# A change to a kernel

A Trainium2 kernel in raw Bass. Each change is traced through the code before it is run; then its result is given, and at the end why.

## The inputs

From the reference program:

~~~python
kernel_name = 'mk_adj_ffn_d2_adj_r2_054f98'
~~~

The reference program's inputs, by name, type and shape:

~~~text
x: float32 [64, 128, 128]
adj: int32 [64, 128, 128]
L0_gnn_W: float32 [128, 128]
L0_gnn_a: float32 [256]
L0_ffn_router_w1: float32 [128, 64]
L0_ffn_router_b1: float32 [64]
L0_ffn_router_w2: float32 [64, 6]
L0_ffn_router_b2: float32 [6]
L0_ffn_expert_w1: float32 [6, 128, 128]
L0_ffn_expert_b1: float32 [6, 128]
L0_ffn_expert_w2: float32 [6, 128, 128]
L0_ffn_expert_b2: float32 [6, 128]
L0_ffn_expert_w3: float32 [6, 128, 128]
L0_ffn_expert_b3: float32 [6, 128]
L1_gnn_W: float32 [128, 128]
L1_gnn_a: float32 [256, 1]
L1_ffn_Wr: float32 [128, 8]
L1_ffn_br: float32 [8]
L1_ffn_W1: float32 [8, 128, 256]
L1_ffn_b1: float32 [8, 256]
L1_ffn_W2: float32 [8, 256, 128]
L1_ffn_b2: float32 [8, 128]
L1_ffn_gamma: float32 [128]
L1_ffn_beta: float32 [128]
~~~

## The kernel

This version passes the check below. Parts that the changes do not touch are left out, as marked.

~~~python
import concourse.bass as bass
from concourse import mybir
F32 = mybir.dt.float32
F32R = mybir.dt.float32r
BF16 = mybir.dt.bfloat16
I32 = mybir.dt.int32
U32 = mybir.dt.uint32
ALU = mybir.AluOpType
ACT = mybir.ActivationFunctionType
AX = mybir.AxisListType.X
P = 128
NG = 64
GG = 4
N = NG // GG
GW = GG * P
E0 = 6
RH = 64
# ... lines 18 to 33 left out
LEAD = {"norm0": 3, "attn0": 2, "route": 1, "experts": 0, "attn1": -1, "pool": -2}
# ... lines 35 to 45 left out
def norm_stage(nc, name):
# ... lines 47 to 59 left out
    st["xn_ready"] = nc.alloc_semaphore(name + "_xn_ready")
# ... lines 61 to 71 left out
def norm_root(st, p, eps, minus_half, g, rstd_used):
    p.wait_ge(st["var_ready"], g + 1)
    p.tensor_tensor(st["vare"][:, :], st["mv"][:, :, 1], eps[:, :], ALU.add).then_inc(st["vare_ready"], 1)
    p.wait_ge(st["vare_ready"], g + 1)
    need(p, rstd_used, g)
    p.tensor_tensor(st["rstd"][:, :], st["vare"][:, :], minus_half[:, :], ALU.pow).then_inc(st["rstd_ready"], 1)
# ... lines 78 to 83 left out
def norm_apply_act(st, a, dst, src, g):
    a.wait_ge(st["shift_step"], 2 * g + 2)
    for t in range(GG):
        last = a.activation(dst(t), src(t), ACT.Identity, bias=st["shift"][:, t:t + 1],
                            scale=st["rstd"][:, t:t + 1])
    last.then_inc(st["xn_ready"], 1)
def norm_apply(st, v, dst, src, g):
# ... lines 91 to 94 left out
    last.then_inc(st["xn_ready"], 1)
def attn_stage(nc, name, bank, parts):
# ... lines 97 to 99 left out
    def sem(what):
        return nc.alloc_semaphore(name + "_" + what)
# ... lines 102 to 140 left out
    st["x_ready"] = sem("x_ready")
# ... lines 142 to 186 left out
def attn_act_rows(st, a, g):
    a.wait_ge(st["rows_done"], g + 1)
    need(a, st["z_done"], g)
    a.activation(st["rows"][:, :], st["bank"].bitcast(BF16)[:, 0:P], ACT.Copy).then_inc(st["rows_ready"], 1)
def attn_act_z(st, a, g):
    a.wait_ge(st["z_done"], g + 1)
    need(a, st["x_ready"], g)
    a.activation(st["lk"][:, :], st["bank"][:, :], ACT.Copy).then_inc(st["z_ready"], 1)
def attn_act_exp(st, a, g):
# ... lines 196 to 198 left out
    for t in range(GG):
        s = slice(t * P, (t + 1) * P)
        last = a.activation(st["pr"][:, s], st["lk"][:, s], ACT.Exp, bias=st["nm"][:, t:t + 1])
    last.then_inc(st["pr_ready"], 1)
def attn_act_prT(st, a, g):
    a.wait_ge(st["prT_done"], g + 1)
    need(a, st["x_ready"], g)
    a.activation(st["prT"][:, :], st["bank"][:, :], ACT.Copy).then_inc(st["prT_ready"], 1)
def attn_act_elu(st, a, g):
# ... lines 208 to 210 left out
    a.activation(st["lk"][:, :], st["lk"][:, :], ACT.Relu, bias=1.0, scale=-1.0).then_inc(st["yneg_ready"], 1)
# ... lines 212 to 237 left out
def attn_dve_negative(st, v, x, const_ready, g):
# ... lines 239 to 241 left out
    v.tensor_tensor(x[:, cols(g)], st["prT"][:, :], st["lk"][:, :], ALU.subtract).then_inc(st["x_ready"], 1)
# ... lines 243 to 252 left out
def attn_pool_negative(st, p, x, const_ready, g):
# ... lines 254 to 257 left out
    p.tensor_tensor(x[:, cols(g)], st["prT"][:, :], st["lk"][:, :], ALU.subtract).then_inc(st["x_ready"], 1)
def build(nc, A, out):
    def sb(name, shape, dt=F32):
        return nc.alloc_sbuf_tensor(name, shape, dt)
    def sem(name):
        return nc.alloc_semaphore(name)
    bank = [nc.alloc_psum_tensor("bank%d" % b, [P, GW], F32)[:, :] for b in range(4)]
    wide = nc.alloc_psum_tensor("wide", [P, 4 * GW], F32)
    bank += [wide[:, b * GW:(b + 1) * GW] for b in range(4)]
    b_h2, b_h1, b_out, b_pool, b_at0, b_parts, b_at1, b_misc = bank
# ... lines 268 to 272 left out
    late_z = [b_h2[:, lane[0]], b_out[:, lane[1]]]
    late_parts = [b_at0[:, 0:2 * STRIDE].rearrange("p (t c) -> p t c", t=2),
                  b_misc[:, 0:2 * STRIDE].rearrange("p (t c) -> p t c", t=2)]
# ... lines 276 to 285 left out
    minus_half = sb("minus_half", [P, GG])
    minus_one = sb("minus_one", [P, GG])
    eps = sb("eps", [P, GG])
# ... lines 289 to 292 left out
    at0 = attn_stage(nc, "at0", b_at0, at0_parts)
    at1 = attn_stage(nc, "at1", b_at1, at1_parts)
    rn = norm_stage(nc, "route")
# ... lines 296 to 298 left out
    xnTh = sb("xnTh", [P, 2, GW], F32R)
    xnTl = sb("xnTl", [P, 2, GW], F32R)
    rw1h = sb("rw1h", [P, RH], F32R)
    rw1l = sb("rw1l", [P, RH], F32R)
    rb1 = sb("rb1", [RH, 1])
    rh = sb("rh", [RH + 1, GW])
    rw2 = sb("rw2", [RH + 1, E0])
# ... lines 306 to 309 left out
    w2 = sb("w2", [P, E0, P])
    w3 = sb("w3", [P, E0, P])
    b1 = sb("b1", [P, E0])
    b2 = sb("b2", [P, E0])
# ... lines 314 to 361 left out
    hid = [at0["lk"], at0["pr"], p_xn, w2[:, 0:GG, :].rearrange("p a d -> p (a d)")]
# ... lines 363 to 371 left out
    small_loaded = sem("small_loaded")
# ... lines 373 to 389 left out
    xnTh_ready = sem("xnTh_ready")
    xnTl_ready = sem("xnTl_ready")
    rh_done = sem("rh_done")
    rh_ready = sem("rh_ready")
# ... lines 394 to 440 left out
    def rounds(eng, body, end=N - 4):
        for i in range(-3, 3):
            body(i, i)
        with eng.Fori(3, end, 2) as i:
            body(i, 3)
            body(i + 1, 4)
        for i in range(end + 1, N + 2):
            body(i, i)
    def chosen(engine, first, count):
        return nc.values_load_multi_w_load_instructions(
            gidx[0:1, bass.ds(first * 2, 2 * count)], engines=(engine,), min_val=0, max_val=E1 - 1,
            skip_runtime_bounds_check_because="clamped to these bounds where gidx is written")[1]
    def live(stage, i0, shift=0):
        return 0 <= i0 + LEAD[stage] + shift < N
    def last(i0):
        return i0 == N - 1 - LEAD["pool"]
    def newest(i, i0, stage):
        lead = LEAD[stage] + 1
# ... lines 459 to 461 left out
    with nc.Block() as block:
        @block.sync
        def _(sp):
            xg = A["x"].rearrange("(g t) p d -> g p t d", t=GG)
            ag = A["adj"].rearrange("(g t) p d -> g p t d", t=GG)
            def load_late():
                w2d = A["L1_ffn_W2"].rearrange("e (c f) d -> f e c d", c=FC)
                for c in range(FC):
                    sp.dma_start(W2[:, :, c * P:(c + 1) * P], w2d[:, :, c, :]).then_inc(late_loaded, 16)
                with nc.allow_non_contiguous_dma(reason="bias columns, once"):
                    for c in range(FC):
                        sp.dma_start(b1col[:, c, :], A["L1_ffn_b1"][:, c * P:(c + 1) * P].rearrange("e p -> p e"))\
                            .then_inc(late_loaded, 16)
                sp.dma_start(b2e[:, :], A["L1_ffn_b2"]).then_inc(late_loaded, 16)
                sp.dma_start(wr[:, :], A["L1_ffn_Wr"]).then_inc(late_loaded, 16)
                sp.dma_start(br[:, :], A["L1_ffn_br"].partition_broadcast(NG)).then_inc(late_loaded, 16)
                sp.dma_start(gamma[:, :], A["L1_ffn_gamma"].partition_broadcast(P)).then_inc(late_loaded, 16)
                sp.dma_start(beta[:, :], A["L1_ffn_beta"].partition_broadcast(P)).then_inc(late_loaded, 16)
# ... lines 480 to 495 left out
            sp.dma_start(at0["w"][:, 0:P], A["L0_gnn_W"]).then_inc(early_loaded, 16)
            sp.dma_start(at1["w"][:, 0:P], A["L1_gnn_W"]).then_inc(early_loaded, 16)
            def weights(g, par, ahead):
                settle(sp, const_ready)
                sp.wait_ge(wrow_ready, g + 1)
                sp.dma_start(w_dram[par].rearrange("e (t p) -> (e t) p", p=P), wrow[0:KW, :]).then_inc(w_stored, 16)
                settle(sp, const_ready)
                sp.wait_ge(w_stored, 16 * g + 16)
                for e in range(E0):
                    if e == 4:
                        ahead()
                    settle(sp, const_ready)
                    need(sp, h2w_ready, (g - 1) * E0 + e + 1)
                    sp.dma_start(wide_w[:, e, :], w_dram[par, e].partition_broadcast(P)).then_inc(w_loaded[e], 16)
            load(0, -1)
            load(1, 1)
            sp.wait_ge(b3_zero, 1)
# ... lines 513 to 518 stand in the diff
                    if i0 >= 1 - LEAD["norm0"] and live("norm0", i0, 1):
                        load(i + 4, i0 % 2)
                if live("route", i0):
                    weights(i + 1, (i0 + 1) % 2, ahead)
                else:
                    ahead()
            rounds(sp, body, N - 6)
            sp.wait_ge(h2w_ready, N * E0)
            sp.dma_start(w1r, A["L1_ffn_W1"].rearrange("e d f -> d e f")).then_inc(w1_resident, 16)
            def load_w1(g, par, first=0, count=GG):
                picked = chosen(mybir.EngineType.SP, GG * g + first, count)
                for t in range(first, first + count):
                    slot = GG * par + t
                    need(sp, up_done, GG * g + t + 1 - SLOT)
                    for k in range(2):
                        sp.dma_start(w1c[:, slot, k, :], A["L1_ffn_W1"][bass.ds(picked[2 * (t - first) + k], 1)]
# ... lines 535 to 555 left out
        def _(p):
# ... lines 557 to 566 left out
            p.memset(minus_half[:, :], -0.5).then_inc(const_ready, 1)
            p.memset(eps[:, :], EPS).then_inc(const_ready, 1)
# ... lines 569 to 578 left out
                p.affine_select(out=spread[:, :, :, :].rearrange("p w t d -> p (w t) d"),
                                in_=spread[:, :, :, :].rearrange("p w t d -> p (w t) d"),
                                compare_op=ALU.not_equal, fill=1.0, base=-q,
                                pattern=[[-16, 2 * GG], [0, P]], channel_multiplier=1).then_inc(spread_step, 1)
            def later_constants():
                p.memset(level[:, :, :], JUST_BELOW).then_inc(const_step, 1)
                p.memset(tilemark[:, :, :], 0.0).then_inc(const_step, 1)
                p.memset(wgt[:, :, :], 0.0).then_inc(const_step, 1)
                p.wait_ge(const_step, 6)
                p.affine_select(out=level[:, :, :], in_=level[:, :, :], compare_op=ALU.is_gt, fill=0.0, base=0,
                                pattern=[[1, E0], [-1, E0]], channel_multiplier=0).then_inc(level_ready, 1)
                p.affine_select(out=tilemark[:, :, :], in_=tilemark[:, :, :], compare_op=ALU.not_equal, fill=1.0,
                                base=0, pattern=[[-1, GG], [-GG, P // GG]], channel_multiplier=1)\
                    .then_inc(const_step, 1)
            def expert_numbers():
# ... lines 594 to 603 stand in the diff
                    attn_pool_split(at0, p, zero, N)
                if live("attn1", i0, -1) and not last(i0):
                    attn_pool_negative(at1, p, x, const_ready, i - 2)
                if live("attn1", i0) and i0 != N:
                    attn_pool_split(at1, p, zero, i - 1)
                if last(i0):
                    norm_root(rn, p, eps, minus_half, N, rn["xn_ready"])
                    p.wait_ge(rn["rstd_ready"], N + 1)
                    p.tensor_tensor(rn["shift0"][:, :], rn["mv"][:, :, 0], rn["rstd"][:, :], ALU.mult)\
                        .then_inc(rn["shift_step"], 1)
                    p.wait_ge(rn["shift_step"], 1)
                    p.tensor_tensor(rn["shift"][:, :], rn["shift0"][:, :], minus_one[:, :], ALU.mult)\
                        .then_inc(rn["shift_step"], 1)
                    p.tensor_copy(rstd3[:, (N - 1) * GG:N * GG], rn["rstd"][:, :])
                elif live("pool", i0):
                    g = i - 2
                    norm_root(pn, p, eps, minus_half, g, pn["xn_ready"])
                    norm_shift(pn, p, minus_one, g)
                    p.tensor_copy(rstd3[:, bass.ds(g * GG, GG)], pn["rstd"][:, :])
                if live("norm0", i0):
                    norm_root(at0["norm"], p, eps, minus_half, i + 3, at0["wh_ready"])
                if live("route", i0, 1) and i0 != -LEAD["route"]:
                    norm_root(rn, p, eps, minus_half, i + 2, rn["xn_ready"])
                if i0 == -LEAD["norm0"]:
                    later_constants()
                if i0 == 1 - LEAD["norm0"]:
# ... lines 630 to 633 left out
            def group(g, g0, par):
                if g0 > 1:
                    finish(g - 2, par)
                if g0 > 0:
                    norm_root(fn, p, eps, minus_half, g - 1, fn["xn_ready"])
# ... lines 639 to 642 left out
            def finish(g, par):
                p.wait_ge(fn["xn_ready"], g + 1)
# ... lines 645 to 649 left out
            with p.Fori(4, N - 1, 2) as g:
                group(g, 4, 0)
                group(g + 1, 5, 1)
            finish(N - 2, 0)
            norm_root(fn, p, eps, minus_half, N - 1, fn["xn_ready"])
        @block.scalar
        def _(a):
            with nc.allow_non_contiguous_dma(reason="bias columns, once"):
                a.dma_start(at0["a"][:, :], A["L0_gnn_a"].rearrange("(t p) -> p t", p=P)).then_inc(early_loaded, 16)
                a.dma_start(at1["a"][:, :], A["L1_gnn_a"].rearrange("(t p) a -> p (t a)", p=P))\
                    .then_inc(early_loaded, 16)
                a.dma_start(rb1[:, :], A["L0_ffn_router_b1"].unsqueeze(1)).then_inc(small_loaded, 16)
                a.dma_start(rw2[0:RH, :], A["L0_ffn_router_w2"]).then_inc(small_loaded, 16)
                a.dma_start(rw2[RH:RH + 1, :], A["L0_ffn_router_b2"].unsqueeze(0)).then_inc(small_loaded, 16)
                a.dma_start(b1[:, :], A["L0_ffn_expert_b1"].rearrange("e p -> p e")).then_inc(small_loaded, 16)
# ... lines 665 to 675 stand in the diff
                a.wait_ge(l2_done, n + 1)
                need(a, h2w_ready, n - 1)
                a.activation(h2[:, e % 2, :], b_h2[:, :], ACT.Relu, bias=b2[:, e:e + 1]).then_inc(h2_ready, 1)
            def relu1(n, e):
                a.wait_ge(l1_done, n + 1)
                a.activation(h1[:, e % 2, :], b_h1[:, :], ACT.Relu, bias=b1[:, e:e + 1]).then_inc(h1_ready, 1)
            def x_tile(g):
                return lambda t: x[:, bass.ds(g * GW + t * P, P)]
            def buf_tile(buf):
                return lambda t: buf[:, t * P:(t + 1) * P]
            def pooled(g):
                a.wait_ge(p_xnT_done, g + 1)
                for t in range(GG):
                    m = bass.ds(g * GG + t, 1)
                    last = a.activation(xnT3[:, bass.ds(g * GW + t * P, P)], b_pool[:, t * P:(t + 1) * P],
                                        ACT.Copy, accum_out=msum[:, m])
                last.then_inc(xnT3_ready, 1)
            def late_attention():
# ... lines 694 to 698 left out
                a.activation(at0["rows"][:, :], b_out.bitcast(BF16)[:, 0:P], ACT.Copy).then_inc(at0["rows_ready"], 1)
                for q in range(2):
                    a.wait_ge(at0["z_done"], N + 1 + q)
                    need(a, at0["x_ready"], N)
                    a.activation(at0["lk"][:, lane[q]], late_z[q], ACT.Copy).then_inc(at0["z_ready"], 1)
                for q in range(2):
                    a.wait_ge(at0["lk_ready"], N + 1 + q)
                    a.wait_ge(at0["nm_ready"], N + 1 + q)
                    for t in range(2 * q, 2 * q + 2):
                        c = slice(t * P, (t + 1) * P)
                        last_t = a.activation(at0["pr"][:, c], at0["lk"][:, c], ACT.Exp, bias=at0["nm"][:, t:t + 1])
# ... lines 710 to 713 left out
                for q in range(2):
# ... lines 715 to 717 left out
                    a.activation(at0["lk"][:, lane[q]], at0["lk"][:, lane[q]], ACT.Relu, bias=1.0, scale=-1.0)\
                        .then_inc(at0["yneg_ready"], 1)
            def body(i, i0):
                if i0 == N:
                    late_attention()
                if i0 >= N:
                    return
                run = live("experts", i0)
                if i0 == -LEAD["route"]:
                    a.wait_ge(small_loaded, SMALL)
                    a.wait_ge(split_step, 5)
                attn0, attn1, route, pool = (live(k, i0) for k in ("attn0", "attn1", "route", "pool"))
                n = i * E0
                if run and i0 > 0:
                    relu2(n, 0)
                if live("attn1", i0, -1):
# ... lines 734 to 773 stand in the diff
                    a.wait_ge(route_step, ROUTE * (i + 1) + 2)
                    a.activation(pe0[:, :, :], lgd[:, :, :], ACT.Exp).then_inc(pe0_ready, 1)
                if i0 == -LEAD["route"]:
                    route_exp()
# ... lines 778 to 784 stand in the diff
                    route_exp()
                if attn1:
                    attn_act_rows(at1, a, i - 1)
                if route:
                    a.wait_ge(route_step, ROUTE * (i + 1) + 5)
                    a.activation(pq[:, :, :], pd[:, :, :], ACT.Exp).then_inc(pq_ready, 1)
                if pool:
                    need(a, p_xnT_done, i - 2)
                    norm_apply_act(pn, a, buf_tile(p_xn), x_tile(i - 2), i - 2)
                if run:
                    relu2(n + 4, 4)
# ... lines 796 to 802 stand in the diff
                    relu1(n + 5, 5)
                if attn1:
                    attn_act_z(at1, a, i - 1)
                if pool:
                    pooled(i - 2)
                if live("attn0", i0, 1):
                    attn_act_xT(at0, a, i + 3)
# ... lines 810 to 815 stand in the diff
                if attn1:
                    attn_act_exp(at1, a, i - 1)
                if route:
                    g = i + 1
                    a.wait_ge(wrow_ready, g + 1)
                    need(a, l2_done, (g - 1) * E0 + 3)
                    a.activation(wrows[:, :], wrow[:, :], ACT.Copy).then_inc(wrow_high, 1)
                if i0 == -LEAD["route"]:
                    relu2(1, 1)
            rounds(a, body)
            a.wait_ge(msum_done, 2)
            a.activation(msum[:, NG - 2 * GG:NG], b_pool[:, 0:2 * GG], ACT.Copy).then_inc(msum_ready, 1)
            a.wait_ge(head_dve, 2)
            a.activation(hd[:, 3, :], hd[:, 0, :], ACT.Exp, bias=hd[:, 2, 0:1]).then_inc(head_act, 1)
# ... lines 830 to 839 left out
            def gelus(m, t, experts):
                a.wait_ge(up_done, m + 1)
                need(a, down_done, m - 3)
                for j in range(2 * FC):
                    k, c = j // FC, j % FC
                    s = slice(j * P, (j + 1) * P)
                    last = a.activation(hid[t][:, s], up_bank[t][:, s], ACT.Gelu,
                                        bias=b1col[:, c, bass.ds(experts[k], 1)])
# ... lines 848 to 854 left out
            def group(g, g0, par):
                picked = chosen(mybir.EngineType.Activation, GG * g, GG)
                if g0 == 0:
# ... lines 858 to 862 left out
                    a.activation(hd[:, 10, 2:4], eps[0:NG, 0:2], ACT.Gelu)
# ... lines 864 to 885 left out
        def _(v):
# ... lines 887 to 895 left out
            def split_w1():
                v.wait_ge(raw_loaded, RAW)
                v.memset(rh[RH:RH + 1, :], 1.0).then_inc(split_step, 1)
                raw = h1[:, :, :].rearrange("p a f -> p (a f)")[:, 0:E0 * P]
                v.tensor_copy(w1h[:, :], raw).then_inc(split_step, 1)
                v.tensor_copy(rw1h[:, :], h2[:, 0, 0:RH]).then_inc(split_step, 1)
                v.wait_ge(split_step, 3)
                v.tensor_tensor(w1l[:, :], raw, w1h[:, :].bitcast(F32), ALU.subtract).then_inc(split_step, 1)
                v.tensor_tensor(rw1l[:, :], h2[:, 0, 0:RH], rw1h[:, :].bitcast(F32), ALU.subtract)\
                    .then_inc(split_step, 1)
            def split_b3():
                v.wait_ge(small_loaded, SMALL)
                v.wait_ge(const_step, 7)
                v.wait_ge(level_ready, 1)
                v.tensor_reduce(rowtile[:, :], tilemark[:, :, :], AX, ALU.max).then_inc(split_step, 1)
                v.tensor_copy(b3h[:, :], b3[:, :]).then_inc(split_step, 1)
# ... lines 912 to 918 stand in the diff
            def x_tile(g):
                return lambda t: x[:, bass.ds(g * GW + t * P, P)]
            def buf_tile(buf):
                return lambda t: buf[:, t * P:(t + 1) * P]
            def make_mask(g, par):
                v.wait_ge(adj_loaded, 16 * g + 16)
                v.tensor_scalar(mask[:, cols(g)], adj_in[:, par, :], 0.0, MASKED, ALU.is_le, ALU.mult)\
                    .then_inc(mask_ready, 1)
            def weigh(n, g, e):
                v.wait_ge(h2_ready, n + 1)
                v.wait_ge(w_loaded[e], 16 * g + 16)
                need(v, l3_done, n - 1)
                v.tensor_tensor(h2w[:, e % 2, :], h2[:, e % 2, :], wide_w[:, e, :], ALU.mult).then_inc(h2w_ready, 1)
            def route_first(g):
                base = ROUTE * g
                v.wait_ge(lg_done, g + 1)
                lg = b_misc[:, 0:GG * E0].rearrange("p (t e) -> p t e", t=GG)
# ... lines 936 to 980 left out
            def weight_rows(g):
# ... lines 982 to 985 left out
                v.tensor_copy(wrow[:, :], b_misc[0:KB, 0:P]).then_inc(wrow_ready, 1)
            def weight_low(g):
                v.wait_ge(wrow_high, g + 1)
                low = slice(32, 32 + KW)
                v.tensor_tensor(wrows[low, :], wrow[low, :], wrows[low, :].bitcast(F32), ALU.subtract)\
                    .then_inc(wrow_low, 1)
            def measure(st, g, source_ready, value, src=None):
                settle(v, const_ready)
                v.wait_ge(source_ready, value)
                need(v, st["var_ready"], g)
                norm_measure(st, v, src or x_tile(g), g, st["xn_ready"] if st in (rn, pn) else st["rstd_ready"])
            def late_attention():
                v.wait_ge(l3_done, N * E0)
                v.wait_ge(at1["x_ready"], N - 2)
                v.tensor_tensor(xe[:, 1 - N % 2, :], b_out[:, :], x[:, cols(N - 1)], ALU.add).then_inc(x_experts_ready, 1)
                measure(at1["norm"], N - 1, x_experts_ready, N, lambda t: xe[:, 1 - N % 2, t * P:(t + 1) * P])
# ... lines 1002 to 1018 left out
                measure(pn, N - 2, at1["x_ready"], N - 1)
# ... lines 1020 to 1031 left out
                for q in range(2):
                    xh = slice((N - 1) * GW + 2 * q * P, (N - 1) * GW + 2 * (q + 1) * P)
                    v.wait_ge(at0["elu_ready"], N + 1 + q)
                    v.wait_ge(at0["yneg_ready"], N + 1 + q)
                    v.tensor_tensor(x[:, xh], at0["prT"][:, lane[q]], at0["lk"][:, lane[q]], ALU.subtract)\
                        .then_inc(at0["x_ready"], 1)
                measure(rn, N, at0["x_ready"], N + 2, x_tile(N - 1))
                v.wait_ge(r_xnT_done, N)
                norm_apply(pn, v, buf_tile(r_xn), x_tile(N - 2), N - 2)
                v.wait_ge(p_xnT_done, N - 2)
                norm_apply(rn, v, buf_tile(p_xn), x_tile(N - 1), N)
            def body(i, i0):
                if i0 == N:
                    late_attention()
                if i0 >= N:
                    return
# ... lines 1048 to 1065 stand in the diff
                    v.wait_ge(l3_done, i * E0)
                    need(v, at1["x_ready"], i - 2)
                    v.tensor_tensor(xe[:, (i0 + 1) % 2, :], b_out[:, :], x[:, cols(i - 1)], ALU.add)\
                        .then_inc(x_experts_ready, 1)
                if live("attn1", i0, -1):
                    attn_dve_y(at1, v, i - 2)
                if attn1:
                    measure(at1["norm"], i - 1, x_experts_ready, i, lambda t: xe[:, (i0 + 1) % 2, t * P:(t + 1) * P])
                def route_low(g, par):
                    v.wait_ge(xnTh_ready, g + 1)
                    v.tensor_tensor(xnTl[:, par, :], b_misc[:, :], xnTh[:, par, :].bitcast(F32),
                                    ALU.subtract).then_inc(xnTl_ready, 1)
                if run and i0 > 0:
                    weigh(n, i, 0)
                if route and i0 != 0:
                    route_low(i + 1, (i0 + 1) % 2)
                if run and i0 > 0:
# ... lines 1083 to 1095 stand in the diff
                if live("norm0", i0) and i0 != -LEAD["route"]:
                    make_mask(i + 3, (i0 + 1) % 2)
                if i0 == -LEAD["attn0"]:
                    split_b3()
                if pool:
# ... lines 1101 to 1113 stand in the diff
                if i0 == -LEAD["route"]:
                    measure(at0["norm"], 2, x_loaded, 16 * 3)
                    make_mask(2, 0)
                if attn0:
                    attn_dve_positive(at0, v, x[:, cols(i + 2)], const_ready, i + 2)
                    attn_dve_negative(at0, v, x, const_ready, i + 2)
                if run:
                    weigh(n + 4, i, 4)
                if attn1:
                    attn_dve_max(at1, v, i - 1)
                if live("route", i0, 1) and i0 != -LEAD["route"]:
                    measure(rn, i + 2, at0["x_ready"], i + 3)
                if route and i0 != -LEAD["route"]:
                    weight_rows(i + 1)
                if run:
                    weigh(n + 5, i, 5)
# ... lines 1130 to 1139 left out
            step(v.scalar_tensor_tensor(h(0), b_misc[0:NG, 0:E1], 1.0 / P, br[:, :], ALU.mult, ALU.add))
# ... lines 1141 to 1148 left out
            step(v.reciprocal(h(5), b_misc[0:NG, 0:E1]))
# ... lines 1150 to 1160 left out
            v.tensor_scalar(gidx[0:1, 0:2 * NG].rearrange("p (m k) -> p k m", k=2),
                            b_misc[0:1, 0:2 * NG].rearrange("p (k m) -> p k m", k=2),
# ... lines 1163 to 1175 left out
            v.tensor_copy(gatesT[:, :], b_misc[0:E1, GW // 2:GW // 2 + NG]).then_inc(bmix_step, 1)
# ... lines 1177 to 1179 left out
            v.tensor_copy(bmix[:, :], b_misc[0:NG, GW // 2 + NG:GW // 2 + NG + P]).then_inc(bmix_step, 1)
            def tail_sum(g, par):
# ... lines 1182 to 1198 left out
                norm_measure(fn, v, buf_tile(sm[par]), g, fn["xn_ready"])
# ... lines 1200 to 1275 left out
        def _(pe):
# ... lines 1277 to 1280 left out
            def busy_fill(i0, count):
                if -LEAD["attn0"] <= i0 < 0:
                    busy(b_pool, count)
# ... lines 1284 to 1297 left out
            def layer1(n, g, par, e):
                ws = slice(e * P, (e + 1) * P)
                pe.matmul(b_h1[:, :], w1h[:, ws], xnTh[:, par, :], start=True, stop=False)
                pe.matmul(b_h1[:, :], w1l[:, ws], xnTh[:, par, :], start=False, stop=False)
                pe.matmul(b_h1[:, :], w1h[:, ws], xnTl[:, par, :], start=False, stop=True)\
                    .then_inc(l1_done, 1)
            def layer2(n, e):
                pe.wait_ge(h1_ready, n + 1)
                need(pe, h2_ready, n)
                pe.matmul(b_h2[:, :], w2[:, e, :], h1[:, e % 2, :], start=True, stop=True).then_inc(l2_done, 1)
            def bias3(g):
                pe.wait_ge(wrow_low, g + 1)
                need(pe, x_experts_ready, g)
                pe.matmul(b_out[:, :], wrows[:, :], b3x[:, :, :].rearrange("p t d -> p (t d)"), start=True, stop=False,
                          skip_group_check=True)
            def layer3(n, e):
                pe.wait_ge(h2w_ready, n + 1)
                for t in range(GG):
                    s = slice(t * P, (t + 1) * P)
                    last = pe.matmul(b_out[:, s], h2w[:, e % 2, s], w3[:, e, :], start=False,
                                     stop=(e == E0 - 1), skip_group_check=True)
                last.then_inc(l3_done, 1)
            def weights_transpose(g):
                pe.wait_ge(route_step, ROUTE * (g + 1))
                pe.transpose(b_misc[0:KB, 0:P], wgt[:, :, :].rearrange("p r c -> p (r c)")[:, 0:KB], ident[:, :])\
                    .then_inc(wrow_done, 1)
            def route_transpose(i, i0):
                pe.wait_ge(rn["xn_ready"], i + 2)
                need(pe, wrow_ready, i + 1)
                for t in range(GG):
# ... lines 1328 to 1339 stand in the diff
                for t in range(GG):
                    last = pe.matmul(b_misc[:, t * E0:(t + 1) * E0], rh[:, t * P:(t + 1) * P], rw2[:, :],
                                     start=True, stop=True)
                last.then_inc(lg_done, 1)
            def pool_transpose(i, i0):
                g = i - 2
                pe.wait_ge(pn["xn_ready"], g + 1)
                need(pe, xnT3_ready, g)
                for t in range(GG):
                    q = slice(t * P, (t + 1) * P)
                    last = pe.transpose(b_pool[:, q], p_xn[:, q], ident[:, :])
                last.then_inc(p_xnT_done, 1)
            def late_attention():
                layer3(N * E0 - 1, E0 - 1)
# ... lines 1354 to 1368 left out
                pe.transpose(b_out.bitcast(BF16)[:, 0:P], at0["src"][:, :], identb[:, :]).then_inc(at0["rows_done"], 1)
# ... lines 1370 to 1399 left out
                pool_sums(rn, N - 1, N + 1, 2, GG)
# ... lines 1401 to 1408 left out
            def body(i, i0):
# ... lines 1410 to 1413 left out
                run = live("experts", i0)
                attn0, attn1, route, pool = (live(k, i0) for k in ("attn0", "attn1", "route", "pool"))
                par = i0 % 2
                n = i * E0
                if i0 == -LEAD["attn0"]:
                    pe.wait_ge(spread_step, 6)
                    pe.wait_ge(ones_ready, 2)
                if i0 == -LEAD["route"]:
                    pe.wait_ge(small_loaded, SMALL)
                    pe.wait_ge(split_step, 5)
                if i0 == 0:
                    pe.wait_ge(split_step, 12)
                if run and i0 > 0:
                    layer2(n, 0)
                if live("attn1", i0, -1):
# ... lines 1429 to 1439 stand in the diff
                if attn0:
# ... lines 1441 to 1497 stand in the diff
                    attn_pe_scores(at1, pe, identb, mask, spread, i - 1)
                if run:
                    layer3(n + 3, 3)
                if pool:
                    pool_transpose(i, i0)
                if i0 == -LEAD["route"]:
                    layer2(0, 0)
                    weights_transpose(0)
                    layer1(1, 0, 1 - par, 1)
                if live("attn0", i0, 1):
                    busy_fill(i0, 5 if i0 < -LEAD["route"] else 0)
                    if i0 == -LEAD["norm0"]:
                        pe.wait_ge(wc_ready, 1)
                        attn_pe_transpose_x(at0, pe, ident, x, 0, x_loaded, 16)
# ... lines 1512 to 1514 left out
                    busy_fill(i0, 3 if i0 < -LEAD["route"] else 0)
                if route and i0 != -LEAD["route"]:
                    weights_transpose(i + 1)
                if run:
                    layer2(n + 5, 5)
                if live("experts", i0, 1) and run:
                    pe.wait_ge(xnTl_ready, i + 2)
                    layer1(n + 6, i + 1, 1 - par, 0)
                if run:
                    layer3(n + 4, 4)
                if live("attn0", i0, 1):
                    need(pe, at0["y_ready"], newest(i, i0, "attn0"))
                    attn_pe_project(at0, pe, i + 3)
                if i0 == -LEAD["route"]:
                    layer2(1, 1)
            rounds(pe, body)
            pe.wait_ge(late_loaded, LATE)
            def last_transposes(st, normed, src, bank):
                pe.wait_ge(st["xn_ready"], normed)
# ... lines 1534 to 1539 left out
            pe.matmul(b_misc[0:NG, 0:E1], msum[:, :], wr[:, :], start=True, stop=True).then_inc(head_pe, 1)
            last_transposes(rn, N + 1, p_xn, b_at0)
            pe.wait_ge(head_dve, 5)
            pe.matmul(b_misc[0:NG, 0:E1], ones[0:NG, 0:NG], hd[:, 4, :], start=True, stop=True)\
# ... lines 1544 to 1546 left out
            for k in range(2):
                last_t = pe.matmul(b_misc[0:1, k * NG:(k + 1) * NG], pairs[:, 2 + k:3 + k], ident[0:NG, 0:NG],
# ... lines 1549 to 1553 left out
            def gates_rows():
                pe.wait_ge(bmix_step, E1 + 1)
                pe.matmul(b_misc[0:E1, GW // 2:GW // 2 + NG], gates[:, 0, :], ident[0:NG, 0:NG], start=True,
# ... lines 1557 to 1560 left out
            def bias_rows():
                pe.wait_ge(bmix_step, E1 + 2)
                pe.matmul(b_misc[0:NG, GW // 2 + NG:GW // 2 + NG + P], gatesT[:, :], b2e[:, :], start=True, stop=True,
# ... lines 1564 to 1611 left out
_INS = ["x", "adj", "L0_gnn_W", "L0_gnn_a", "L0_ffn_router_w1", "L0_ffn_router_b1", "L0_ffn_router_w2",
        "L0_ffn_router_b2", "L0_ffn_expert_w1", "L0_ffn_expert_b1", "L0_ffn_expert_w2", "L0_ffn_expert_b2",
        "L0_ffn_expert_w3", "L0_ffn_expert_b3", "L1_gnn_W", "L1_gnn_a", "L1_ffn_Wr", "L1_ffn_br",
# ... lines 1615 to 1629 left out
~~~

## The check

Each version is built for the chip and then run in the instruction-level simulator with its race detector on. The run must end, and the outputs must be finite and agree with the reference within bounds. A version can fail by a data race, a semaphore race, a deadlock, NaN or inf, wrong values, a read of memory that it has not written, or a refusal by the build. The simulator fills memory that was never written with NaN and refuses most reads of bytes that still belong to an earlier tile.

## Change 1, to the kernel above

~~~diff
--- before.py
+++ after.py
@@ -513,6 +513,10 @@
             for q in range(3):
                 sp.dma_start(b3[32 * q:32 * q + KW, :],
                              A["L0_ffn_expert_b3"].unsqueeze(1).broadcast_to([E0, GG, P])).then_inc(small_loaded, 16)
+            with nc.allow_non_contiguous_dma(reason="bias columns, once"):
+                sp.dma_start(b2[:, :], A["L0_ffn_expert_b2"].rearrange("e p -> p e")).then_inc(small_loaded, 16)
+            sp.dma_start(w2[:, :, :], A["L0_ffn_expert_w2"].rearrange("e d h -> d e h")).then_inc(small_loaded, 16)
+            sp.dma_start(w3[:, :, :], A["L0_ffn_expert_w3"].rearrange("e d h -> d e h")).then_inc(small_loaded, 16)
             load_late()
             def body(i, i0):
                 def ahead():
@@ -594,10 +598,10 @@
                 for e in range(E1):
                     p.memset(expert[:, e:e + 1], float(e)).then_inc(bmix_step, 1)
             def body(i, i0):
+                if i0 == 0:
+                    norm_root(rn, p, eps, minus_half, 1, rn["xn_ready"])
                 if live("attn0", i0):
                     attn_pool_split(at0, p, zero, i + 2)
-                if i0 == 0:
-                    norm_root(rn, p, eps, minus_half, 1, rn["xn_ready"])
                 if live("attn1", i0):
                     norm_root(at1["norm"], p, eps, minus_half, i - 1, at1["wh_ready"])
                 if i0 == N:
@@ -665,11 +669,6 @@
                 a.dma_start(h2[:, 0, 0:RH], A["L0_ffn_router_w1"]).then_inc(raw_loaded, 16)
                 a.dma_start(h1[:, :, :].rearrange("p a f -> p (a f)")[:, 0:E0 * P],
                             A["L0_ffn_expert_w1"].rearrange("e d h -> d e h")).then_inc(raw_loaded, 16)
-                a.dma_start(b2[:, :], A["L0_ffn_expert_b2"].rearrange("e p -> p e")).then_inc(small_loaded, 16)
-                a.dma_start(w2[:, :, :], A["L0_ffn_expert_w2"].rearrange("e d h -> d e h"))\
-                    .then_inc(small_loaded, 16)
-                a.dma_start(w3[:, :, :], A["L0_ffn_expert_w3"].rearrange("e d h -> d e h"))\
-                    .then_inc(small_loaded, 16)
             a.wait_ge(const_ready, 5)
             a.activation(at0["nm"][:, :], eps[:, :], ACT.Copy)
             def relu2(n, e):
@@ -734,40 +733,45 @@
                     attn_act_prT(at1, a, i - 2)
                 if run and i0 > 0:
                     relu1(n + 1, 1)
-                if attn0:
-                    attn_act_rows(at0, a, i + 2)
-                if i0 == 0:
-                    relu1(2, 2)
                 def route_high(g, par):
                     a.wait_ge(r_xnT_done, g + 1)
                     need(a, l1_done, (g - 1) * E0)
                     a.activation(xnTh[:, par, :], b_misc[:, :], ACT.Copy).then_inc(xnTh_ready, 1)
-                if route and i0 != 0:
+                if i0 == 0:
+                    relu1(2, 2)
+                    relu2(2, 2)
+                if i0 == -LEAD["route"]:
+                    route_high(0, 0)
+                if attn0:
+                    attn_act_rows(at0, a, i + 2)
+                if route and i0 > 0:
                     route_high(i + 1, (i0 + 1) % 2)
+                if i0 == 0:
+                    route_high(1, 1)
+                    relu1(3, 3)
                 if run and i0 > 0:
                     relu2(n + 1, 1)
                 if live("attn1", i0, -1):
                     attn_act_elu(at1, a, i - 2)
                 if attn0:
                     attn_act_z(at0, a, i + 2)
-                def route_relu(g):
+                def route_relu(g, of=b_misc):
                     a.wait_ge(rh_done, g + 1)
                     need(a, lg_done, g)
-                    a.activation(rh[0:RH, :], b_misc[0:RH, :], ACT.Relu, bias=rb1[:, :]).then_inc(rh_ready, 1)
+                    a.activation(rh[0:RH, :], of[0:RH, :], ACT.Relu, bias=rb1[:, :]).then_inc(rh_ready, 1)
                 if run and i0 > 0:
                     relu1(n + 2, 2)
-                if i0 == 0:
-                    route_high(1, 1)
                 if attn1:
                     attn_act_xT(at1, a, i - 1)
-                if run:
+                if run and i0 > 0:
                     relu2(n + 2, 2)
-                if route and i0 != 0:
-                    route_relu(i + 1)
-                if run:
+                if route:
+                    route_relu(i + 1, b_out if i0 == -LEAD["route"] else b_misc)
+                if run and i0 > 0:
                     relu1(n + 3, 3)
                 if i0 == 0:
-                    route_relu(1)
+                    relu2(3, 3)
+                    relu1(4, 4)
                 if attn0:
                     attn_act_exp(at0, a, i + 2)
                 def route_exp():
@@ -778,7 +782,7 @@
                     relu1(0, 0)
                 if attn0:
                     attn_act_prT(at0, a, i + 2)
-                if run:
+                if run and i0 > 0:
                     relu2(n + 3, 3)
                     relu1(n + 4, 4)
                 if route and i0 != -LEAD["route"]:
@@ -796,7 +800,6 @@
                 if i0 == -LEAD["route"]:
                     a.wait_ge(wrow_done, 1)
                     a.activation(wrow[:, :], b_misc[0:KB, 0:P], ACT.Copy).then_inc(wrow_ready, 1)
-                    relu2(0, 0)
                 if attn0:
                     attn_act_elu(at0, a, i + 2)
                 if run:
@@ -810,6 +813,7 @@
                 if run:
                     relu2(n + 5, 5)
                 if i0 == -LEAD["route"]:
+                    relu2(0, 0)
                     relu1(1, 1)
                 elif live("experts", i0, 1):
                     relu1(n + 6, 0)
@@ -912,7 +916,9 @@
                 v.wait_ge(split_step, 7)
                 v.tensor_tensor(b3l[:, :], b3[:, :], b3h[:, :].bitcast(F32), ALU.subtract).then_inc(split_step, 1)
                 v.wait_ge(split_step, 8)
-                for t in range(GG):
+                place_b3(0, 2)
+            def place_b3(first, end):
+                for t in range(first, end):
                     v.tensor_scalar(b3x[0:64, t, :], b3h[0:64, :].bitcast(F32), rowtile[0:64, t:t + 1], None, ALU.mult)
                     v.tensor_scalar(b3x[64:KB, t, :], b3l[64:KB, :], rowtile[64:KB, t:t + 1], None, ALU.mult)\
                         .then_inc(split_step, 1)
@@ -1048,18 +1054,21 @@
                 run = live("experts", i0)
                 n = i * E0
                 attn0, attn1, route, pool = (live(k, i0) for k in ("attn0", "attn1", "route", "pool"))
+                if i0 == 0:
+                    measure(rn, 1, at0["x_ready"], 2)
+                    weight_low(0)
                 if attn0:
                     attn_dve_wh(at0, v, i + 2)
                 if i0 == -LEAD["attn0"]:
                     split_w1()
                 if i0 == 0:
-                    measure(rn, 1, at0["x_ready"], 2)
-                    weight_low(0)
                     weigh(0, 0, 0)
                     weigh(1, 0, 1)
                 if route:
                     need(v, r_xnT_done, i + 1)
                     norm_apply(rn, v, buf_tile(r_xn), x_tile(i + 1), i + 1)
+                if i0 == -LEAD["route"]:
+                    place_b3(2, GG)
                 if live("route", i0, -1) and i0 != 0:
                     weight_low(i)
                 if live("experts", i0, -1):
@@ -1083,13 +1092,14 @@
                     weigh(n + 1, i, 1)
                 if i0 == 0:
                     route_low(1, 1)
+                    weigh(2, 0, 2)
                 if live("attn1", i0, -1):
                     attn_dve_positive(at1, v, xe[:, i0 % 2, :], const_ready, i - 2)
                 if attn0:
                     attn_dve_max(at0, v, i + 2)
                 if live("norm0", i0) and i0 != -LEAD["route"]:
                     measure(at0["norm"], i + 3, x_loaded, 16 * (i + 3) + 16)
-                if run:
+                if run and i0 > 0:
                     weigh(n + 2, i, 2)
                 if attn1:
                     attn_dve_wh(at1, v, i - 1)
@@ -1101,13 +1111,15 @@
                     measure(pn, i - 2, at1["x_ready"], i - 1)
                 if route:
                     route_first(i + 1)
+                if i0 == 0:
+                    weigh(3, 0, 3)
                 if route:
                     route_rank(i + 1)
                 if i0 == -LEAD["route"]:
                     route_weights(0)
                 if attn0:
                     attn_dve_y(at0, v, i + 2)
-                if run:
+                if run and i0 > 0:
                     weigh(n + 3, i, 3)
                 if route and i0 != -LEAD["route"]:
                     route_weights(i + 1)
@@ -1328,12 +1340,13 @@
                     q = slice(t * P, (t + 1) * P)
                     last = pe.transpose(b_misc[:, q], r_xn[:, q], ident[:, :])
                 last.then_inc(r_xnT_done, 1)
-            def route_hidden(g, par):
+            def route_hidden_high(g, par, to=b_misc):
                 pe.wait_ge(xnTh_ready, g + 1)
+                pe.matmul(to[0:RH, :], rw1h[:, :], xnTh[:, par, :], start=True, stop=False)
+                pe.matmul(to[0:RH, :], rw1l[:, :], xnTh[:, par, :], start=False, stop=False)
+            def route_hidden_low(g, par, to=b_misc):
                 pe.wait_ge(xnTl_ready, g + 1)
-                pe.matmul(b_misc[0:RH, :], rw1h[:, :], xnTh[:, par, :], start=True, stop=False)
-                pe.matmul(b_misc[0:RH, :], rw1l[:, :], xnTh[:, par, :], start=False, stop=False)
-                pe.matmul(b_misc[0:RH, :], rw1h[:, :], xnTl[:, par, :], start=False, stop=True)\
+                pe.matmul(to[0:RH, :], rw1h[:, :], xnTl[:, par, :], start=False, stop=True)\
                     .then_inc(rh_done, 1)
             def route_logits(g):
                 pe.wait_ge(rh_ready, g + 1)
@@ -1429,11 +1442,13 @@
                     attn_pe_transpose_probs(at1, pe, ident, i - 2)
                 if live("experts", i0, -1):
                     layer3(n - 1, E0 - 1)
-                if run:
-                    if i0 == 0:
-                        layer1(n + 2, i, par, 2)
-                    else:
-                        layer1(n + 1, i, par, 1)
+                if i0 == 0:
+                    layer1(2, 0, 0, 2)
+                    bias3(0)
+                    layer3(0, 0)
+                    layer2(2, 2)
+                elif run:
+                    layer1(n + 1, i, par, 1)
                 if live("attn1", i0, -1):
                     need(pe, at0["wh_ready"], newest(i, i0, "attn0"))
                     attn_pe_aggregate(at1, pe, i - 2)
@@ -1441,57 +1456,68 @@
                     if i0 == -LEAD["attn0"]:
                         pe.wait_ge(spread_step, 6)
                     busy_fill(i0, 12)
+                    if i0 == -LEAD["route"]:
+                        route_transpose(i, i0)
                     attn_pe_rows(at0, pe, identb, i + 2)
-                    busy_fill(i0, 3)
-                if route and i0 != 0:
+                    busy_fill(i0, 3 if i0 == -LEAD["attn0"] else 0)
+                if route and i0 >= 0:
                     route_transpose(i, i0)
+                if i0 == -LEAD["route"]:
+                    route_hidden_high(0, 0, b_out)
+                if i0 == 0:
+                    layer1(3, 0, 0, 3)
+                    layer3(1, 1)
                 if run and i0 > 0:
                     layer2(n + 1, 1)
                 if attn0:
                     pe.wait_ge(mask_ready, i + 3)
                     attn_pe_scores(at0, pe, identb, mask, spread, i + 2)
-                if run:
-                    if i0 > 0:
-                        layer1(n + 2, i, par, 2)
+                if run and i0 > 0:
+                    layer1(n + 2, i, par, 2)
                     bias3(i)
                 if attn1:
                     attn_pe_transpose_x(at1, pe, ident, xe[:, (i0 + 1) % 2, :], i - 1, x_experts_ready, i)
-                if i0 == 0:
-                    route_transpose(0, 0)
-                if run:
+                if run and i0 > 0:
                     layer3(n, 0)
-                if route and i0 != 0:
-                    busy_fill(i0, 3)
-                    route_hidden(i + 1, 1 - par)
-                    if i0 == -LEAD["route"]:
-                        layer1(0, 0, 1 - par, 0)
-                if run:
+                if route and i0 >= 0:
+                    route_hidden_high(i + 1, 1 - par)
+                    route_hidden_low(i + 1, 1 - par)
+                if i0 == -LEAD["route"]:
+                    route_hidden_low(0, 0, b_out)
+                    layer1(0, 0, 1 - par, 0)
+                if run and i0 > 0:
                     layer2(n + 2, 2)
                     layer1(n + 3, i, par, 3)
                 if i0 == 0:
-                    route_hidden(1, 1)
+                    layer2(3, 3)
+                    layer1(4, 0, 0, 4)
                 if attn1:
                     need(pe, at1["y_ready"], newest(i - 1, i0 - 1, "attn1"))
                     attn_pe_project(at1, pe, i - 1)
-                if run:
+                if run and i0 > 0:
                     layer3(n + 1, 1)
                 if route:
                     route_logits(i + 1)
+                if i0 == 0:
+                    layer3(2, 2)
+                    layer2(4, 4)
                 if attn0:
                     busy_fill(i0, 16 if i0 == -LEAD["attn0"] else 0)
                     attn_pe_transpose_probs(at0, pe, ident, i + 2)
                     busy_fill(i0, 3)
-                if run:
+                if run and i0 > 0:
                     layer2(n + 3, 3)
                     layer1(n + 4, i, par, 4)
+                if i0 == 0:
+                    layer1(5, 0, 0, 5)
                 if attn1:
                     attn_pe_rows(at1, pe, identb, i - 1)
-                if run:
+                if run and i0 > 0:
                     layer3(n + 2, 2)
                 if attn0:
                     need(pe, at1["wh_ready"], newest(i, i0, "attn1"))
                     attn_pe_aggregate(at0, pe, i + 2)
-                if run:
+                if run and i0 > 0:
                     layer2(n + 4, 4)
                     layer1(n + 5, i, par, 5)
                 if attn1:
~~~

### Trace

1. The hunks in order:
   - SP: the `b2`, `w2` and `w3` loads move here from ACT, still on `small_loaded`.
   - Pool: at `i0 == 0`, `norm_root(rn, ..., 1, ...)` goes ahead of `attn_pool_split`.
   - ACT: three loads leave. The round is reordered at `i0` -1 and 0 (`route_high`, `relu1`, `relu2`), and `route_relu` can read `b_out`. `relu2(0,0)` goes to the end of round -1.
   - DVE: `place_b3` is split 0..2 and 2..4. `measure(rn,1)` and `weight_low(0)` go first in round 0. `weigh(2)` and `weigh(3)` move.
   - PE: `route_hidden` is split into `route_hidden_high` (waits `xnTh_ready`) and `route_hidden_low` (waits `xnTl_ready`), with a target bank of `b_misc` or `b_out`. Rounds -1 and 0 are reordered.

2. Loads. Does a count change? Three increments of 16 leave ACT and three arrive on SP, so `SMALL` still equals the total. Users wait for the full `SMALL`: ACT and PE in round -1, DVE in `split_b3`. Using the full total also covers DMAs that finish in any order. Destinations and sources are the same, so they remain legal.

3. `place_b3`. `split_step` reaches 5 in `split_w1`, then 7 and 8, and two trips give 10. The second call, in DVE round -1, gives 12. PE at `i0 == 0` has `pe.wait_ge(split_step, 12)` before `bias3(0)`. The second call reads `b3h`, `b3l` and `rowtile`, all covered by the earlier `v.wait_ge(split_step, 8)` on the same queue. Closed.

4. Round -1, group 0, in `b_out`.
   - PE issues `route_transpose(-1,-1)` after `rn["xn_ready"] >= 1`, then the rows of at0.
   - ACT `route_high(0,0)` waits `r_xnT_done >= 1` and stands before `attn_act_rows`, so it does not wait on later PE work.
   - PE `route_hidden_high(0,0,b_out)` waits `xnTh_ready >= 1`. DVE `route_low(0,0)` still reads `b_misc`, a different bank, so there is no overlap.
   - `route_hidden_low` waits `xnTl_ready >= 1`, and ACT reads `b_out` after `rh_done >= 1`.
   - `route_logits(0)` waits `rh_ready >= 1` before overwriting `b_misc`. That follows `xnTl_ready`, so both readers are finished.
   - `bias3(0)` rewrites `b_out` in round 0 behind the same `rh_ready`.

   The accumulation group in `b_out` starts with `start=True`; scores and rows of at0 use their own bank, `b_at0`. Closed.

5. Round -1 tail. Could `relu2(0,0)` at the end block anything? It waits `l2_done >= 1`, from `layer2(0,0)`, which needs `h1_ready >= 1` from `relu1(0,0)` earlier on ACT. `layer1(1,...)` follows `layer2(0,0)`, whose `h1_ready` wait protects `b_h1`. PE's last `layer2(1,1)` needs `h2_ready >= 1` and `h1_ready >= 2`, both issued in ACT's round -1 before its own `relu2(1,1)`. No cycle shows.

6. Round 0, expert chain.
   - PE runs `layer1(2)`, `bias3(0)` (`wrow_low >= 1`, from DVE `weight_low(0)` at the head), `layer3(0,0)` (`h2w_ready >= 1`), then `layer2(2,2)` (`h1_ready >= 3`, `h2_ready >= 2`).
   - ACT runs `relu1(2)` and `relu2(2)` (`l2_done >= 3`, `h2w_ready >= 1`).
   - `layer1(3)` follows the `h1_ready >= 3` wait, so `b_h1` is free.
   - `weigh(2)` needs `h2_ready >= 3` and `l3_done >= 1`; both are earlier in their queues.
   - ACT `relu1(3)` precedes `route_relu(1)`. PE `layer2(3,3)` needs `h1_ready >= 4` and `h2_ready >= 3`.
   - `relu2(3)`, `relu1(4)`, then PE `layer3(2,2)` and `layer2(4,4)` (`h1_ready >= 5`) also proceed.
   - The ACT write of `wrows` for group 1 needs `l2_done >= 3`; `bias3(0)` precedes `layer2(2,2)` on PE, and matmuls complete in program order.

   No deadlock is visible here.

7. Round 0, router bank. Who still reads `b_misc` when group 1's hidden matmuls write it? `route_transpose(0,0)` fills all of `b_misc`. ACT copies it to `xnTh[:, 1]` and increments `xnTh_ready` to 2. DVE `route_low(1,1)` waits `xnTh_ready >= 2` and then reads `b_misc[:, :]`, incrementing `xnTl_ready` only when done. PE now has:
   - `pe.wait_ge(xnTh_ready, g + 1)` with g = 1, followed at once by `pe.matmul(to[0:RH, :], rw1h..., start=True)` with `to=b_misc`;
   - `pe.wait_ge(xnTl_ready, g + 1)` only afterwards, in `route_hidden_low`.

   Both the DVE read and the PE write are released by the same increment to 2. The removed function waited for both semaphores before its first matmul.

8. Does another PE wait order them? In round 0 PE has `layer3(1,1)` before this, waiting `h2w_ready >= 2`. DVE issues `weigh(1, 0, 1)` before `route_low(1,1)`, and `weigh(2,...)`, the next `h2w_ready`, after it. So value 2 says nothing about `route_low`. `mask_ready >= 3` comes from `make_mask(2, 0)` in round -1. The scores stage's row values come from ACT's `attn_act_rows`. Its interior is left out, but a wait there on DVE work such as `attn_dve_max(at0, ...)`, which itself follows the scores, could not serve. `attn_dve_wh(at0)` precedes `route_low`.

9. A middle round, i = 10: PE's last DVE-related wait before `route_hidden_high(11, ...)` is `layer3(60, 0)`, `h2w_ready >= 61`. DVE order is `weigh(60)`, `route_low(11)`, `weigh(61)`. `x_experts_ready` comes earlier still. The hole repeats every steady round up to the last route group.

10. Overlap: PE writes partitions 0..63 of `b_misc`, columns 0..511. DVE reads partitions 0..127 of the same 2 KiB bank. The Trainium skill's PSUM page says two engines on one bank and quadrant at once raise a collision. The bytes themselves overlap as well: `xnTl` could take router sums in place of normalised values.

11. Pool's swap: `norm_root(rn,...,1)` needs DVE `measure(rn,1)`, now at DVE's head in round 0, waiting `x_ready >= 2`, produced in round -1. No cycle.

12. Weighing: rounds -1 and the head of round 0 appear sound, the loads and `b3x` counts close, and no deadlock precedes. The first fault expected is in round 0: the `route_hidden_high(1, 1)` write to `b_misc` is unordered with the `route_low(1, 1)` read. It is an ordering gap on every schedule, so the race detector should report it before any value comparison.

Verdict before the run: it fails with a data race (chance of passing: 4 in 100).

### Result

The version failed with a data race.

~~~text
PsumBankConflict: PSUM bank conflict (core 0): PE WRITE(wide) and the earlier DVE READ(wide) both use PSUM bank 7, partitions 0-31, and nothing orders them: the earlier instruction is DVE instruction #111 and engine PE is only synchronized with DVE instructions through #110.
Prior Instruction I-3431 : DVE TensorTensor wait:S[xnTh_ready]>=2 out=[dt.float32r@xnTl_set+512:[[1024, 128], [1, 512]]] in=[dt.float32@wide_set+1536:[[2048, 128], [1, 512]], dt.float32@xnTh_set+512:[[1024, 128], [1, 512]]] op=AluOpType.subtract  update:S[xnTl_ready]++1
Current Instruction I-5600 :  PE Matmult wait:S[xnTh_ready]>=2 out=[dt.float32@wide_set+1536:[[2048, 64], [1, 512]]] in=[dt.float32r@xnTh_set+512:[[1024, 128], [1, 512]], dt.float32r@rw1h_set:[[64, 128], [1, 64]]] start_tensor_calc=True stop_tensor_calc=False tile_size=(128, 64) tile_position=(0, 0) 
~~~

## Trying a fix

Step 7 found it: DVE #111 is `route_low(1, 1)`, released at `xnTh_ready` 2; the PE write to bank 7 (`b_misc`) waits only for that too. Step 9 extends it to steady rounds. The `b_misc` call needs `xnTl_ready >= i + 2` first; the `b_out` call does not.

~~~diff
--- before.py
+++ after.py
@@ -1481,4 +1481,5 @@
                     layer3(n, 0)
                 if route and i0 >= 0:
+                    pe.wait_ge(xnTl_ready, i + 2)
                     route_hidden_high(i + 1, 1 - par)
                     route_hidden_low(i + 1, 1 - par)
~~~

`xnTl_ready` reaches `i + 2` only when `route_low(i + 1)` has read `b_misc`, so every hidden matmul into that bank follows the read. In round 0 the DVE work ahead needs only `h2_ready` up to 2, earlier PE work and `route_high(1, 1)`, none behind the new wait. No count changes. The early `b_out` matmuls of round -1 stay. The remaining risk is a hidden fault in the reordered rounds, especially in left-out attention waits. Chance of passing: 89 in 100.

The patched version passed the check.

The run confirms that the added order satisfies the check; the patched version was not run on a chip. The patch cures the fault. It gives up the overlap of the two high matmuls with `route_low` from round 0 on. The same wait could stand in `route_hidden_high` for `to=b_misc`. The forecast's "needs only `h2_ready` up to 2" is false: `weight_low(0)` also waits `wrow_high >= 1`, and `weigh` waits `w_loaded[e]`. Both are produced by work that ACT and SP issue in round -1, so neither stands behind the new wait.

## Why change 1 failed

Uses of one PSUM bank and quadrant by two engines must be ordered, by one semaphore or a chain of them, by the message and the Trainium skill's PSUM page. A shared producer, here ACT, does not order its two consumers. Before the change both waits of `route_hidden` stood ahead of its first matmul, so `xnTl_ready`, incremented by the reading instruction itself, protected the bank. By that page an overlap on a chip raises an error and spoils reads; here the matmul also overwrites the bytes being read.

The trace in hindsight. The trace forecast the right fault. Step 7 decided it, and step 8 removed two other candidates: the work behind `h2w_ready >= 2` and `mask_ready >= 3` stands before `route_low(1, 1)` on DVE. Step 8 does not list `rn["xn_ready"] >= 2` in `route_transpose`, whose DVE work also precedes the read. Step 9 holds in its count for the steady rounds, and so does step 3 in its count of `split_step` to 12.

Step 4 on `b_at0` and step 8 on the scores rest partly on left-out lines. The patched version, with only this wait added, passed, so the check found no fault in the moved loads, `b_out` or the reordered expert chain.

To carry over. When a wait comes to stand later than a write that it used to precede, as when a function with several leading waits is split, list which earlier uses of the destination it covered. Here a wait that looked like an operand wait (`xnTl_ready`) also protected `b_misc` from being overwritten while DVE read it.
